# A change to a kernel

A Trainium2 kernel in raw Bass. Each change is traced through the code before it is run; then its result is given, and at the end why.

## The inputs

From the reference program:

~~~python
kernel_name = 'mk_audio_tower_d1_tok_audfeat512_r4_164f15'
~~~

The reference program's inputs, by name, type and shape:

~~~text
x: float32 [64, 512, 128]
L0_tok_W0: float32 [128, 1024]
L0_tok_b0: float32 [128]
L0_tok_pos0: float32 [1, 127, 128]
L0_tok_W1: float32 [128, 2048]
L0_tok_b1: float32 [128]
L0_tok_pos1: float32 [1, 63, 128]
L0_tok_W2: float32 [128, 4096]
L0_tok_b2: float32 [128]
L0_tok_pos2: float32 [1, 31, 128]
L0_tok_scale_emb: float32 [3, 128]
L0_attn_W_qkv: float32 [128, 1536]
L0_attn_W_out: float32 [512, 128]
L0_attn_b_out: float32 [128]
L0_ffn_gate_w: float32 [8, 128]
L0_ffn_gate_b: float32 [8]
L0_ffn_sw1: float32 [2, 512, 128]
L0_ffn_sb1: float32 [2, 512]
L0_ffn_sw2: float32 [2, 128, 512]
L0_ffn_sb2: float32 [2, 128]
L0_ffn_rw1: float32 [8, 512, 128]
L0_ffn_rb1: float32 [8, 512]
L0_ffn_rw2: float32 [8, 128, 512]
L0_ffn_rb2: float32 [8, 128]
~~~

## The kernel

This version passes the check below. Parts that the changes do not touch are left out, as marked.

~~~python
from contextlib import ExitStack
import concourse.bass as bass
from concourse import mybir
F32 = mybir.dt.float32
F32R = mybir.dt.float32r
I32 = mybir.dt.int32
ACT = mybir.ActivationFunctionType
ALU = mybir.AluOpType
AX = mybir.AxisListType
P = 128
PATCH = (8, 16, 32)
CTX = 512
NTOK = tuple((CTX - p) // (p // 2) + 1 for p in PATCH)
TOFF = (0, NTOK[0], NTOK[0] + NTOK[1])
T = sum(NTOK)
TP = T + 1
NB = 2
NT = NB * TP
IC = TP // 2
NI = (IC, T - IC)
BATCH = 64
G = BATCH // NB
HEADS, DH = 8, 64
HALF = HEADS // 2 * P
NEXP, NSH = 8, 2
FF = 512
FB = FF // P
BLOCKS = (NSH + NEXP) * FB
EPS = 1e-5
# ... lines 30 to 34 left out
CW = 2 * XB
WCH = 1024
LAG = 3
SLOTS = BLOCKS + LAG
UNITS = NB * HEADS
# ... lines 40 to 61 stand in the diff
        self.f, self.h, self.n = f, h, n
        self.nf, self.nh, self.nn = nf, nh, nn
        self.g, self.i = g, i
    def at(self, count, f=0, h=0, n=0):
        static = self.nf * f + self.nh * h + self.nn * n + count
        if self.i is None:
            return static
        return self.i * (f * self.f + h * self.h + n * self.n) + static
# ... lines 70 to 78 left out
def wait(eng, sem, value):
    if not isinstance(value, int) or value > 0:
        eng.wait_ge(sem, value)
def attention_and_experts(nc, run, newton):
    pass
def build(nc, xT, w0T, w1T, w2T, posT, b0, b1, b2, seT, wqkT, wvT, woutT, b_out,
          gateT, gate_b, ew, eb1, sb2T, rb2, out):
    hs = nc.dram_tensor("h_scratch", (G, P, NT), F32, kind="Internal").ap()
    with ExitStack() as keep:
        def sbuf(name, shape, dt=F32, ctx=keep):
            return ctx.enter_context(nc.sbuf_tensor(name, shape, dt))
        def sem(name):
            return keep.enter_context(nc.semaphore(name))
        banks = [keep.enter_context(nc.psum_tensor(f"bank{i}", [P, 512], F32)) for i in range(8)]
# ... lines 93 to 102 left out
        sb2_sum = sbuf("sb2_sum", [P, 1])
        ident = sbuf("ident", [P, P])
        id8 = sbuf("id8", [NEXP, NEXP], F32R)
        mean_w = sbuf("mean_w", [P, P])
# ... lines 107 to 112 left out
        flag = sbuf("flag", [1, 1], I32)
        with ExitStack() as first:
# ... lines 115 to 154 left out
            with nc.Block() as block:
# ... lines 156 to 235 left out
                def _(dve):
# ... lines 237 to 255 left out
                    for c, (kind, a, q) in enumerate(chunks):
# ... lines 257 to 261 left out
                        nc.vector.tensor_tensor(dst, raw[c % 2][:, 0:n], hi.bitcast(F32),
                                                ALU.subtract).then_inc(lo_done, 1)
                    def low(k, par):
                        for q in range(4):
                            dve.wait_ge(hi_done, chunk_no(k, q) + 1)
                            cols = slice(q * CW, (q + 1) * CW)
                            nc.vector.tensor_tensor(x_lo[par][:, cols], raw[q % 2][:], x_hi[par][:, cols].bitcast(F32),
                                                    ALU.subtract).then_inc(lo_done, 1)
                    def bank_out(k, par, use, dst_b, nb, s, width):
# ... lines 271 to 274 left out
                        nc.vector.tensor_tensor(stage[par][:, dst_b:dst_b + nb, off:off + n], src, add,
                                                ALU.add).then_inc(emb_out, 1)
                    def outs(k, par, wait_store):
                        if wait_store is not None:
# ... lines 279 to 296 left out
                def _(pe):
                    pe.wait_ge(small, 13 * 16)
                    for half in range(2):
                        for j in range(HEADS // 2):
                            h = half * HEADS // 2 + j
                            last = nc.tensor.matmul(banks[half][:, j * P:(j + 1) * P], wv_raw[:, h * P:(h + 1) * P],
                                                    wo_raw[:, h * P:(h + 1) * P], start=True, stop=True)
                        last.then_inc(fold_done, 1)
                    def products(out_ap, s, j, par, b0_, nb, n, first_, last_):
# ... lines 306 to 309 left out
                        cols = slice(j * P, (j + 1) * P)
# ... lines 311 to 313 left out
                    def step(k, par, cold=False):
# ... lines 315 to 318 left out
                        for use, s, b0_, nb in ((0, 0, 0, 4), (1, 0, 4, 4), (2, 1, 0, SB), (3, 2, 0, SB)):
# ... lines 320 to 325 left out
                            for j in range(PATCH[s]):
                                last = products(o, s, j, par, b0_, nb, n, j == 0, j == PATCH[s] - 1)
                            last.then_inc(emb_done, 1)
# ... lines 329 to 331 left out
                        step(i * 2 + 2, 0)
                        step(i * 2 + 3, 1)
        with ExitStack() as second:
            def sb2_(name, shape, dt=F32):
# ... lines 336 to 346 stand in the diff
            qk_lo = {(w, r): sb2_(f"{w}_lo{r}", [P, NT], F32R) for w in "qk" for r in range(2)}
            v_hi = sb2_("v_hi", [IC, NB, 2, 2 * HALF], F32R)
            v_lo = sb2_("v_lo", [IC, NB, 2, 2 * HALF], F32R)
            a = [sb2_(f"a{r}", [IC, 2, TP]) for r in range(2)]
            at_hi = [sb2_(f"at_hi{r}", [IC, 2, TP], F32R) for r in range(2)]
            at_lo = [sb2_(f"at_lo{r}", [IC, 2, TP], F32R) for r in range(2)]
            g_hi = [sb2_(f"g_hi{r}", [P, NT], F32R) for r in range(3)]
            g_lo = [sb2_(f"g_lo{r}", [P, NT], F32R) for r in range(3)]
            h_next, h_res, h2, acc = (sb2_(n, [P, NT]) for n in ("h_next", "h_res", "h2", "acc"))
            xc, sq = sb2_("xc", [P, NT]), sb2_("sq", [P, NT])
# ... lines 357 to 362 left out
            ve, rs = sb2_("ve", [IC, 4]), sb2_("rs", [IC, 4])
            lg, ex, pr, cw = (sb2_(n, [IC, 4, NEXP]) for n in ("lg", "ex", "pr", "cw"))
            lmax, lsum, lrec = (sb2_(n, [IC, 4]) for n in ("lmax", "lsum", "lrec"))
            bigger = sb2_("bigger", [IC, 4, NEXP * NEXP])
            pairs = sb2_("pairs", [IC, 4, NEXP * NEXP])
            s_col, s_row, rank = (sb2_(n, [IC, 4, NEXP]) for n in ("s_col", "s_row", "rank"))
            zero_row = sb2_("zero_row", [IC, T])
            nsum, ncnt, nrec = (sb2_(n, [IC, 2]) for n in ("nsum", "ncnt", "nrec"))
# ... lines 371 to 381 stand in the diff
            res_loaded = sem("res_loaded")
# ... lines 383 to 389 stand in the diff
            ln1_rs, ln2_rs = sem("ln1_rs"), sem("ln2_rs")
            x1_done, x2_done = sem("x1_done"), sem("x2_done")
            ln2_pe = sem("ln2_pe")
            z_done = sem("z_done")
# ... lines 394 to 401 left out
            h2_done = sem("h2_done")
            up_done = sem("up_done")
            gelu_done = sem("gelu_done")
            g_hi_done = sem("g_hi_done")
            g_lo_done = sem("g_lo_done")
            dn_done = sem("dn_done")
            comb_done = sem("comb_done")
            acc_done = sem("acc_done")
# ... lines 410 to 415 left out
            flag_done = sem("flag_done")
            worst_done = sem("worst_done")
            HAS_HI = ("q", "k", "v", "cwT")
            def hi_uses(body):
                n = {p: sum(x[2] == p and x[0] in HAS_HI for v in SHARED.values() for x in v) for p in "fhn"}
                return n
# ... lines 422 to 427 stand in the diff
                k = khi = 0
                found = []
                for t in sorted(SHARED):
                    for what, arg, part in SHARED[t]:
                        if {"f": body.f, "h": body.h, "n": body.n}[part]:
                            if t == s:
                                found.append((k, khi, what, arg))
# ... lines 435 to 440 stand in the diff
                emit(Body(0, 1, 1, nb, nb, nb + 1, 0), newton)
                emit(Body(1, 1, 1, nb, nb + 1, nb + 2, 1), newton)
                with eng.Fori(0, G - 3) as i:
# ... lines 444 to 449 stand in the diff
                with eng.Else():
                    eng.nop()
            def sp_body(sp, body, newton):
                if body.n:
                    wait(sp, ln1_xc, body.at(0, n=1))
                    sp.dma_start(h_next[:], hs[body.g + 1]).then_inc(next_loaded, 16)
# ... lines 456 to 461 stand in the diff
            def three(out_ap, s_hi, s_lo, m_hi, m_lo, start=True, stop=True, share=False):
                kw = {"skip_group_check": True} if share else {}
                nc.tensor.matmul(out_ap, s_hi, m_hi, start=start, stop=False, **kw)
                nc.tensor.matmul(out_ap, s_hi, m_lo, start=False, stop=False, **kw)
                return nc.tensor.matmul(out_ap, s_lo, m_hi, start=False, stop=stop, **kw)
            def ln_product(pe, bank, what, src):
                if what == "mean":
                    return nc.tensor.matmul(bank[:, 0:NT], mean_w[:], src[:], start=True, stop=True)
                for c in range(4):
                    cols = slice(c * IC, (c + 1) * IC)
                    if what == "var":
                        last = nc.tensor.matmul(bank[0:IC, c:c + 1], sq[:, cols], mean_w[:, 0:1],
                                                start=True, stop=True)
                    else:
                        last = nc.tensor.matmul(bank[:, cols], rs[:, c:c + 1].broadcast_to([IC, P]),
# ... lines 477 to 483 stand in the diff
                        cols = slice(c * IC, (c + 1) * IC)
                        last = three(sh[0:IC, c * NEXP:(c + 1) * NEXP], x2_hi[:, cols], x2_lo[:, cols],
                                     gate_hi[:], gate_lo[:])
                elif what == "cwT":
                    pe.wait_ge(cw_done, body.at(1, f=1))
                    for c in range(4):
                        last = nc.tensor.transpose(sh[0:NEXP, c * IC:(c + 1) * IC], cw[:, c, :], ident[0:IC, 0:IC])
                elif what == "cwB":
                    sel = id8[:, arg:arg + 1].broadcast_to([NEXP, P])
                    nc.tensor.matmul(sh[:, 0:NT], sel, cwT_hi[:], start=True, stop=False)
                    last = nc.tensor.matmul(sh[:, 0:NT], sel, cwT_lo[:], start=False, stop=True)
                elif what in "qk":
                    cols = slice((what == "k") * 512 + arg * P, (what == "k") * 512 + (arg + 1) * P)
                    last = three(sh[:, 0:NT], wqk_hi[:, cols], wqk_lo[:, cols], x1_hi[:], x1_lo[:])
                elif what == "v":
                    b, c, half = arg
# ... lines 500 to 505 stand in the diff
                    elif what == "var":
                        pe.wait_ge(ln1_sq, body.at(1, n=1))
                    else:
                        pe.wait_ge(ln1_rs, body.at(1, n=1))
                    last = ln_product(pe, sh, what, h_next)
                last.then_inc(sh_done, 1)
            def pe_body(pe, body, newton):
                for s in range(SLOTS):
                    if body.f and 0 <= s - LAG < BLOCKS:
                        d = s - LAG
                        e, fb = divmod(d, FB)
                        cols = slice(e * WCH + 512 + fb * P, e * WCH + 512 + (fb + 1) * P)
                        if (d % FB == 0 and e != 1):
                            wait(pe, comb_done, body.at(max(e - 1, 0), f=9))
                        pe.wait_ge(g_lo_done, body.at(d + 1, f=BLOCKS))
# ... lines 521 to 537 stand in the diff
                        r, rows = p % 2, slice(j * DH, (j + 1) * DH)
# ... lines 539 to 552 stand in the diff
                        pe.wait_ge(relu_done, body.at(u + 1, h=UNITS))
                        for jc in range(2):
                            for c in range(2):
                                last = nc.tensor.transpose(
                                    at[0:NI[jc], jc * TP + c * IC:jc * TP + c * IC + NI[c]],
                                    a[u % 2][0:NI[c], c, jc * IC:jc * IC + NI[jc]], ident[0:NI[c], 0:NI[c]])
                        last.then_inc(at_done, 1)
                    u = values_at(s)
                    if body.h and u is not None:
                        p, b, j = head_of(u)
                        cols = slice((2 * p + j) * P, (2 * p + j + 1) * P)
                        pe.wait_ge(at_lo_done, body.at(u + 1, h=UNITS))
                        if u == 0:
                            wait(pe, h2_done, body.at(0, h=1))
                        for jc in range(2):
                            n = NI[jc]
                            last = three(y[:, b * TP:(b + 1) * TP], v_hi[0:n, b, jc, cols], v_lo[0:n, b, jc, cols],
                                         at_hi[u % 2][0:n, jc, :], at_lo[u % 2][0:n, jc, :],
                                         start=u == 0 and jc == 0, stop=p == 3 and j == 1 and jc == 1, share=True)
                        if u == UNITS - 1:
# ... lines 573 to 581 stand in the diff
                        ln_product(pe, z[0], what, h2).then_inc(ln2_pe, 1)
# ... lines 583 to 588 stand in the diff
                        b, c, half = arg
                        dst, src = v_hi[:, b, c, half * HALF:(half + 1) * HALF], sh[0:IC, :]
                    elif what == "cwT":
                        dst, src = cwT_hi[:], sh[0:NEXP, 0:NT]
                    else:
                        dst, src = qk_hi[what, arg % 2][:], sh[:, 0:NT]
# ... lines 595 to 616 stand in the diff
                    if body.h and u is not None:
                        act.wait_ge(ntau_done, body.at(u + 1, h=UNITS))
                        for c in range(2):
                            last = nc.scalar.activation(a[u % 2][0:NI[c], c, 0:T], z[u % 2][0:NI[c], c * TP:c * TP + T],
                                                        ACT.Relu, bias=ntau[u % 2][0:NI[c], c:c + 1])
                        last.then_inc(relu_done, 1)
                    u = transposes_at(s)
                    if body.h and u is not None:
# ... lines 625 to 656 stand in the diff
                    if what == "v":
# ... lines 658 to 679 stand in the diff
                    nc.vector.tensor_tensor(lg[:], lg[:], lmax[:].unsqueeze(2).broadcast_to([IC, 4, NEXP]),
                                            ALU.subtract).then_inc(lg_done, 1)
# ... lines 682 to 699 stand in the diff
                dve.drain()
                nc.vector.reciprocal(lrec[:], lsum[:])
                dve.drain()
                nc.vector.tensor_tensor(pr[:], ex[:], lrec[:].unsqueeze(2).broadcast_to([IC, 4, NEXP]),
                                        ALU.mult)
                dve.drain()
# ... lines 706 to 709 left out
            def top2(dve, body):
# ... lines 711 to 713 left out
                dve.drain()
                nc.vector.tensor_tensor(rank[:], s_col[:], s_row[:], ALU.subtract)
                dve.drain()
                nc.vector.tensor_tensor(rank[:], rank[:], e_index[:].rearrange("p (c e) -> p c e", c=4), ALU.add)
                dve.drain()
                nc.vector.scalar_tensor_tensor(out=cw[:], in0=rank[:], scalar=1.5, in1=pr[:],
                                               op0=ALU.is_lt, op1=ALU.mult).then_inc(cw_done, 1)
            def threshold(dve, body, u, newton):
                zu, cd = z[u % 2], cand[u % 2]
                def own(n):
                    dve.wait_ge(z_read, body.at(3 * u + n, h=3 * UNITS))
                wait(dve, over_done, body.at(u - 1, h=UNITS))
                dve.wait_ge(z_done, body.at(u + 1, h=UNITS))
# ... lines 727 to 729 left out
                dve.drain()
# ... lines 731 to 733 left out
                dve.drain()
                for c in range(2):
                    last = nc.vector.max(cd[0:NI[c], c, 8:16], z_rest[c][0:NI[c], :])
                last.then_inc(z_read, 1)
                own(1)
                nc.vector.tensor_tensor_scan(sums[:], seg[:], cd[:].rearrange("p c r -> p (c r)"), 0.0,
                                             ALU.mult, ALU.add).then_inc(z_read, 1)
                own(2)
                nc.vector.scalar_tensor_tensor(out=taus[:], in0=sums[:], scalar=-1.0, in1=rinv[:],
                                               op0=ALU.add, op1=ALU.mult).then_inc(z_read, 1)
# ... lines 744 to 746 left out
                if newton:
                    dve.drain()
                    with dve.Fori(0, NEWTON) as _:
                        for c in range(2):
# ... lines 751 to 753 left out
                            dve.drain()
                            nc.vector.tensor_reduce(nsum[0:n, c:c + 1], z_rest[c][0:n, :], AX.X, ALU.add)
                            dve.drain()
                            nc.vector.tensor_scalar(z_rest[c][0:n, :], z_rest[c][0:n, :], 0.0, None, ALU.is_gt)
                            dve.drain()
                            nc.vector.tensor_reduce(ncnt[0:n, c:c + 1], z_rest[c][0:n, :], AX.X, ALU.add)
                            dve.drain()
                            nc.vector.reciprocal(nrec[0:n, c:c + 1], ncnt[0:n, c:c + 1])
                            dve.drain()
                            nc.vector.scalar_tensor_tensor(out=nsum[0:n, c:c + 1], in0=nsum[0:n, c:c + 1], scalar=-1.0,
                                                           in1=nrec[0:n, c:c + 1], op0=ALU.add, op1=ALU.mult)
                            dve.drain()
                            nc.vector.tensor_tensor(nt, nt, nsum[0:n, c:c + 1], ALU.subtract)
                            dve.drain()
                    i = nc.vector.tensor_copy(nrec[0:1, 0:1], nrec[0:1, 0:1])
# ... lines 769 to 774 stand in the diff
                    u = scores_at(s)
                    if body.h and u is not None:
                        threshold(dve, body, u, newton)
                    u = transposes_at(s)
                    if body.h and u is not None:
# ... lines 780 to 796 stand in the diff
                            dve.drain()
# ... lines 798 to 830 stand in the diff
                    u = scores_at(s - 1)
                    if body.h and u is not None:
                        pool.wait_ge(ntau_done, body.at(u + 1, h=UNITS))
                        nc.gpsimd.tensor_tensor(over[:], cand[u % 2][:, :, 15], ntau[u % 2][:], ALU.add).then_inc(over_done, 1)
                        pool.drain()
                        nc.gpsimd.tensor_scalar(over[:], over[:], 0.0, None, ALU.is_gt)
                        pool.drain()
                        nc.gpsimd.tensor_tensor(worst[:], worst[:], over[:], ALU.add)
                        pool.drain()
                    for _, _, what, _ in uses(body, s):
                        if what == "var":
                            pool.wait_ge(ln1_ve, body.at(1, n=1))
                            nc.gpsimd.tensor_tensor(rs[:], ve[:], mhalf[:], ALU.pow).then_inc(ln1_rs, 1)
                    if body.h and LN2.get(s) == "var":
                        pool.wait_ge(ln2_ve, body.at(1, h=1))
                        nc.gpsimd.tensor_tensor(rs[:], ve[:], mhalf[:], ALU.pow).then_inc(ln2_rs, 1)
                    if body.f and s >= 14 and (s - 14) % 4 == 0 and (s - 14) // 4 < NEXP:
                        e = (s - 14) // 4
                        pool.wait_ge(comb_done, body.at(e + 2, f=9))
                        nc.gpsimd.tensor_tensor(acc[:], acc[:], tmp[e % 2], ALU.add).then_inc(acc_done, 1)
            with nc.Block() as block:
                @block.sync
                def _(sp):
                    bodies(sp, lambda b, nw: sp_body(sp, b, nw), 0, False)
                    sp.wait_ge(out_stored, 16 * G)
                    sp.wait_ge(flag_done, 1)
                    rows = sp.value_load(flag[0:1, 0:1])
                    either(sp, rows, lambda: (bodies(sp, lambda b, nw: sp_body(sp, b, nw), 1, True),
# ... lines 859 to 888 stand in the diff
                    pool.wait_ge(flag_done, 1)
                    rows = pool.value_load(flag[0:1, 0:1])
                    either(pool, rows, lambda: bodies(pool, lambda b, nw: pool_body(pool, b, nw), 1, True))
                @block.vector
                def _(dve):
# ... lines 894 to 899 left out
                    dve.drain()
                    nc.vector.memset(nrec[:], 1.0).then_inc(ready, 1)
                    bodies(dve, lambda b, nw: dve_body(dve, b, nw), 0, False)
                    dve.wait_ge(worst_done, 1)
# ... lines 904 to 921 stand in the diff
                    rows = pe.value_load(flag[0:1, 0:1])
                    either(pe, rows, lambda: bodies(pe, lambda b, nw: pe_body(pe, b, nw), 1, True))
def kernel(x, L0_tok_W0, L0_tok_b0, L0_tok_pos0, L0_tok_W1, L0_tok_b1, L0_tok_pos1, L0_tok_W2, L0_tok_b2,
# ... lines 925 to 966 left out
    for name, v in ins.items():
        v = np.ascontiguousarray(v)
        arrays[f"in_{name}"] = v
        args.append(nc.dram_tensor(f"in_{name}", v.shape, mybir.dt.from_np(v.dtype), kind="ExternalInput").ap())
# ... lines 971 to 975 left out
~~~

## The check

Each version is built for the chip and then run in the instruction-level simulator with its race detector on. The run must end, and the outputs must be finite and agree with the reference within bounds. A version can fail by a data race, a semaphore race, a deadlock, NaN or inf, wrong values, a read of memory that it has not written, or a refusal by the build. The simulator fills memory that was never written with NaN and refuses most reads of bytes that still belong to an earlier tile.

## Change 1, to the kernel above

~~~diff
--- before.py
+++ after.py
@@ -40,22 +40,26 @@
 NEWTON = 24
 def head_of(u):
     return u // 4, (u // 2) % 2, u % 2
+def unit_at(s, first):
+    return (s - first) // 2 if (s - first) % 2 == 0 and 0 <= (s - first) // 2 < UNITS else None
 def scores_at(s):
-    return (s - 1) // 2 if s % 2 and 0 <= (s - 1) // 2 < UNITS else None
+    return unit_at(s, 0)
 def transposes_at(s):
-    return (s - 3) // 2 if s % 2 and 0 <= (s - 3) // 2 < UNITS else None
+    return unit_at(s, 2)
 def values_at(s):
-    return (s - 4) // 2 if s % 2 == 0 and 0 <= (s - 4) // 2 < UNITS else None
-SHARED = {0: [("logits", 0, "f")], 3: [("cwT", 0, "f")],
-          8: [("q", 2, "h")], 10: [("k", 2, "h")], 16: [("q", 3, "h")], 18: [("k", 3, "h")],
-          11: [("mean", 0, "n")], 14: [("var", 0, "n")], 19: [("spread", 0, "n")],
-          22: [("v", (0, 0, 0), "n")], 23: [("v", (0, 1, 0), "n")], 24: [("q", 0, "n")],
+    return unit_at(s, 5)
+OUT_AT = 36
+SHARED = {1: [("logits", 0, "f")], 6: [("cwT", 0, "f")],
+          7: [("q", 2, "h")], 8: [("k", 2, "h")], 15: [("q", 3, "h")], 16: [("k", 3, "h")],
+          10: [("mean", 0, "n")], 12: [("var", 0, "n")], 18: [("spread", 0, "n")],
+          22: [("v", (0, 0, 0), "n")], 23: [("q", 0, "n")], 24: [("v", (0, 1, 0), "n")],
           26: [("v", (1, 0, 0), "n")], 27: [("v", (1, 1, 0), "n")], 28: [("k", 0, "n")],
-          35: [("v", (0, 0, 1), "n")], 36: [("q", 1, "n")], 37: [("v", (0, 1, 1), "n")],
-          38: [("k", 1, "n")], 41: [("v", (1, 0, 1), "n")], 42: [("v", (1, 1, 1), "n")]}
+          32: [("q", 1, "n")], 34: [("k", 1, "n")],
+          36: [("v", (0, 0, 1), "n")], 38: [("v", (0, 1, 1), "n")],
+          37: [("mean2", 0, "h")], 40: [("v", (1, 0, 1), "n")], 42: [("v", (1, 1, 1), "n")]}
 for _e in range(NEXP):
-    SHARED.setdefault(5 + 4 * _e, []).append(("cwB", _e, "f"))
-LN2 = {36: "mean", 38: "var", 40: "spread"}
+    SHARED.setdefault(9 + 4 * _e, []).append(("cwB", _e, "f"))
+LN2 = {39: "var", 41: "spread"}
 N_SHARED = {k: sum(x[2] == k for v in SHARED.values() for x in v) for k in "fhn"}
 class Body:
     def __init__(self, f, h, n, nf, nh, nn, g, i=None):
@@ -336,11 +340,11 @@
                 return sbuf(name, shape, dt, second)
             NE = (NSH + NEXP)
             ew_hi, ew_lo = sb2_("ew_hi", [P, NE * WCH], F32R), sb2_("ew_lo", [P, NE * WCH], F32R)
-            rings = sb2_("rings", [P, 7 * NT])
-            cwB = [rings[:, i * NT:(i + 1) * NT] for i in range(3)]
-            g_raw = [rings[:, (3 + i) * NT:(4 + i) * NT] for i in range(2)]
-            tmp = [rings[:, (5 + i) * NT:(6 + i) * NT] for i in range(2)]
-            wst = [rings[:, i * WCH:(i + 1) * WCH] for i in range(3)]
+            rings = sb2_("rings", [P, 6 * NT])
+            cwB = [rings[:, i * NT:(i + 1) * NT] for i in range(2)]
+            g_raw = [rings[:, (2 + i) * NT:(3 + i) * NT] for i in range(2)]
+            tmp = [rings[:, (4 + i) * NT:(5 + i) * NT] for i in range(2)]
+            wst = [rings[:, i * WCH:(i + 1) * WCH] for i in range(2)]
             x1_hi, x1_lo = sb2_("x1_hi", [P, NT], F32R), sb2_("x1_lo", [P, NT], F32R)
             x2_hi, x2_lo = sb2_("x2_hi", [P, NT], F32R), sb2_("x2_lo", [P, NT], F32R)
             qk_hi = {(w, r): sb2_(f"{w}_hi{r}", [P, NT], F32R) for w in "qk" for r in range(2)}
@@ -371,11 +375,11 @@
             z = banks[0:2]
             at = banks[2]
             y = banks[3]
-            sh = banks[4]
-            up = banks[5:7]
+            shb = banks[4:6]
+            up = banks[6]
             dn = banks[7]
             ready = sem("ready")
-            w_loaded = [sem(f"w_loaded{i}") for i in range(3)]
+            w_loaded = [sem(f"w_loaded{i}") for i in range(2)]
             w_hi_done = sem("w_hi_done")
             w_lo_done = sem("w_lo_done")
             next_loaded = sem("next_loaded")
@@ -383,7 +387,7 @@
             out_stored = sem("out_stored")
             sh_done = sem("sh_done")
             sh_hi = sem("sh_hi")
-            sh_free = sem("sh_free")
+            sh_free = [sem("sh_free0"), sem("sh_free1")]
             ln1_xc, ln2_xc = sem("ln1_xc"), sem("ln2_xc")
             ln1_sq, ln2_sq = sem("ln1_sq"), sem("ln2_sq")
             ln1_ve, ln2_ve = sem("ln1_ve"), sem("ln2_ve")
@@ -422,6 +426,14 @@
             N_HI = hi_uses(None)
             def sh_at(body, n):
                 return body.at(n, f=N_SHARED["f"], h=N_SHARED["h"], n=N_SHARED["n"])
+            def sh_bank(body, k):
+                assert body.i is None or sum(N_SHARED.values()) % 2 == 0
+                return (body.nf * N_SHARED["f"] + body.nh * N_SHARED["h"] + body.nn * N_SHARED["n"] + k) % 2
+            def sh_turn(body, k):
+                static = body.nf * N_SHARED["f"] + body.nh * N_SHARED["h"] + body.nn * N_SHARED["n"] + k
+                return static // 2 if body.i is None else body.i * (sum(N_SHARED.values()) // 2) + static // 2
+            def wait_read(eng, body, k):
+                eng.wait_ge(sh_free[sh_bank(body, k)], sh_turn(body, k) + 1)
             def sh_hi_at(body, n):
                 return body.at(n, f=N_HI["f"], h=N_HI["h"], n=N_HI["n"])
             def uses(body, s):
@@ -435,6 +447,8 @@
                             k += 1
                             khi += what in HAS_HI
                 return found
+            def use_of(body, what, arg):
+                return next(k for t in SHARED for k, _, w, a_ in uses(body, t) if (w, a_) == (what, arg))
             def bodies(eng, emit, base, newton):
                 nb = base * G
                 emit(Body(0, 0, 1, nb, nb, nb, -1), newton)
@@ -444,6 +458,8 @@
                     emit(Body(1, 1, 1, nb + 1, nb + 2, nb + 3, i + 2, i), newton)
                 emit(Body(1, 1, 0, nb + G - 2, nb + G - 1, nb + G, G - 1), newton)
                 emit(Body(1, 0, 0, nb + G - 1, nb + G, nb + G, G), newton)
+            def loads_weights(body):
+                return isinstance(body.nh, int) and body.nh == 0 and body.h
             def either(eng, flag_reg, general):
                 with eng.If(flag_reg > 0):
                     general()
@@ -456,6 +472,10 @@
                 if body.h:
                     wait(sp, h2_done, body.at(0, h=1))
                     sp.dma_start(h_res[:], hs[body.g]).then_inc(res_loaded, 16)
+                if loads_weights(body):
+                    for e in range(NE):
+                        wait(sp, w_lo_done, e - 1)
+                        sp.dma_start(wst[e % 2], ew[e]).then_inc(w_loaded[e % 2], 16)
                 if body.f:
                     sp.wait_ge(acc_done, body.at(8, f=8))
                     sp.dma_start(out[body.g - 1], acc[:]).then_inc(out_stored, 16)
@@ -477,7 +497,8 @@
                                                 ident[0:IC, 0:IC], start=True, stop=True)
                 return last
             def pe_shared(pe, body, k, what, arg):
-                wait(pe, sh_free, sh_at(body, k))
+                sh = shb[sh_bank(body, k)]
+                wait(pe, sh_free[sh_bank(body, k)], sh_turn(body, k))
                 if what == "logits":
                     pe.wait_ge(x2_done, body.at(1, f=1))
                     for c in range(4):
@@ -500,6 +521,9 @@
                     rows = slice(b * TP + c * IC, b * TP + (c + 1) * IC)
                     cols = slice(half * HALF, (half + 1) * HALF)
                     last = three(sh[0:IC, :], x1_hi[:, rows], x1_lo[:, rows], wvo_hi[:, cols], wvo_lo[:, cols])
+                elif what == "mean2":
+                    pe.wait_ge(h2_done, body.at(1, h=1))
+                    last = ln_product(pe, sh, "mean", h2)
                 else:
                     if what == "mean":
                         pe.wait_ge(next_loaded, body.at(1, n=1) * 16)
@@ -521,17 +545,10 @@
                         last = three(dn[:, 0:NT], ew_hi[:, cols], ew_lo[:, cols], g_hi[d % 3][:], g_lo[d % 3][:],
                                      start=fb == 0 and e != 1, stop=fb == FB - 1 and e > 1)
                         if e == 1 and fb == FB - 1:
-                            pe.wait_ge(sh_free, sh_at(body, 2))
+                            wait_read(pe, body, use_of(body, "cwT", 0))
                             last = three(dn[:, 0:NT], rb2_hi[:], rb2_lo[:], cwT_hi[:], cwT_lo[:], start=False)
                         if fb == FB - 1 and e >= 1:
                             last.then_inc(dn_done, 1)
-                    if body.f and s < BLOCKS:
-                        e, fb = divmod(s, FB)
-                        cols = slice(e * WCH + fb * P, e * WCH + (fb + 1) * P)
-                        if s == 0:
-                            pe.wait_ge(x2_done, body.at(1, f=1))
-                        wait(pe, gelu_done, body.at(s - 1, f=BLOCKS))
-                        three(up[s % 2][:, 0:NT], ew_hi[:, cols], ew_lo[:, cols], x2_hi[:], x2_lo[:]).then_inc(up_done, 1)
                     u = scores_at(s)
                     if body.h and u is not None:
                         p, b, j = head_of(u)
@@ -539,14 +556,27 @@
                         wait(pe, relu_done, body.at(u - 1, h=UNITS))
                         if u == 0:
                             wait(pe, x2_done, body.at(0, h=1))
-                        pe.wait_ge(sh_free, sh_at(body, 0 if p < 2 else next(
-                            k for t in SHARED for k, _, w, g_ in uses(body, t) if (w, g_) == ("k", p)) + 1))
+                        for w in "qk":
+                            if p >= 2:
+                                wait_read(pe, body, use_of(body, w, p))
+                        if p < 2:
+                            for k in range(2):
+                                wait(pe, sh_free[sh_bank(body, k)], sh_turn(body, k))
                         for c in range(2):
                             q0 = b * TP + c * IC
                             last = three(z[u % 2][0:NI[c], c * TP:(c + 1) * TP],
                                          qk_hi["q", r][rows, q0:q0 + NI[c]], qk_lo["q", r][rows, q0:q0 + NI[c]],
                                          qk_hi["k", r][rows, b * TP:(b + 1) * TP], qk_lo["k", r][rows, b * TP:(b + 1) * TP])
                         last.then_inc(z_done, 1)
+                    if body.f and s < BLOCKS:
+                        e, fb = divmod(s, FB)
+                        cols = slice(e * WCH + fb * P, e * WCH + (fb + 1) * P)
+                        if s == 0:
+                            pe.wait_ge(x2_done, body.at(1, f=1))
+                            if body.i is None and body.nf == 0:
+                                pe.wait_ge(w_lo_done, NE)
+                        wait(pe, gelu_done, body.at(s, f=BLOCKS))
+                        three(up[:, 0:NT], ew_hi[:, cols], ew_lo[:, cols], x2_hi[:], x2_lo[:]).then_inc(up_done, 1)
                     u = transposes_at(s)
                     if body.h and u is not None:
                         wait(pe, at_lo_done, body.at(u, h=UNITS))
@@ -573,9 +603,7 @@
                             last.then_inc(y_done, 1)
                     if body.h and s in LN2:
                         what = LN2[s]
-                        if what == "mean":
-                            pe.wait_ge(h2_done, body.at(1, h=1))
-                        elif what == "var":
+                        if what == "var":
                             pe.wait_ge(ln2_sq, body.at(1, h=1))
                         else:
                             pe.wait_ge(ln2_rs, body.at(1, h=1))
@@ -583,6 +611,7 @@
                     for k, _, what, arg in uses(body, s):
                         pe_shared(pe, body, k, what, arg)
             def act_shared(act, body, k, khi, what, arg):
+                sh = shb[sh_bank(body, k)]
                 if what in HAS_HI:
                     act.wait_ge(sh_done, sh_at(body, k + 1))
                     if what == "v":
@@ -595,22 +624,25 @@
                     nc.scalar.activation(dst, src, ACT.Copy,
                                          scale=DH ** -0.5 if what == "q" else 1.0).then_inc(sh_hi, 1)
                 elif what == "cwB":
-                    wait(act, comb_done, body.at(arg - 1, f=9))
+                    wait(act, comb_done, body.at(arg, f=9))
                     act.wait_ge(sh_done, sh_at(body, k + 1))
-                    nc.scalar.activation(cwB[arg % 3], sh[:, 0:NT], ACT.Copy).then_inc(sh_free, 1)
-                elif what == "var":
-                    pass
+                    nc.scalar.activation(cwB[arg % 2], sh[:, 0:NT], ACT.Copy).then_inc(sh_free[sh_bank(body, k)], 1)
+                elif what == "mean2":
+                    act.wait_ge(ln2_xc, body.at(1, h=1))
+                    nc.scalar.activation(sq[:], xc[:], ACT.Square).then_inc(ln2_sq, 1)
                 elif what == "mean":
                     act.wait_ge(ln1_xc, body.at(1, n=1))
                     nc.scalar.activation(sq[:], xc[:], ACT.Square).then_inc(ln1_sq, 1)
             def act_body(act, body, newton):
                 for s in range(SLOTS):
+                    if loads_weights(body) and s % 4 == 3 and s // 4 < NE:
+                        act_weights(act, s // 4)
                     if body.f and s < BLOCKS:
                         wait(act, g_lo_done, body.at(s - 1, f=BLOCKS))
                         act.wait_ge(up_done, body.at(s + 1, f=BLOCKS))
-                        nc.scalar.activation(g_raw[s % 2], up[s % 2][:, 0:NT], ACT.Gelu,
+                        nc.scalar.activation(g_raw[s % 2], up[:, 0:NT], ACT.Gelu,
                                              bias=up_bias[:, s:s + 1]).then_inc(gelu_done, 1)
-                    if body.f and s == 1:
+                    if body.f and s == 2:
                         act.wait_ge(lg_done, body.at(1, f=1))
                         nc.scalar.activation(ex[:], lg[:], ACT.Exp).then_inc(ex_done, 1)
                     u = scores_at(s - 1)
@@ -625,32 +657,18 @@
                         act.wait_ge(at_done, body.at(u + 1, h=UNITS))
                         nc.scalar.activation(at_hi[u % 2][:, :, 0:T], at[0:IC, 0:NT].rearrange("p (c t) -> p c t", c=2)[:, :, 0:T],
                                              ACT.Copy).then_inc(at_hi_done, 1)
-                    if body.h and LN2.get(s) == "mean":
-                        act.wait_ge(ln2_xc, body.at(1, h=1))
-                        nc.scalar.activation(sq[:], xc[:], ACT.Square).then_inc(ln2_sq, 1)
                     for k, khi, what, arg in uses(body, s):
                         act_shared(act, body, k, khi, what, arg)
-            def act_weights(act):
-                for e in range(NE):
-                    act.wait_ge(w_loaded[e % 3], 16 * (e // 3 + 1))
-                    nc.scalar.activation(ew_hi[:, e * WCH:(e + 1) * WCH], wst[e % 3], ACT.Copy).then_inc(w_hi_done, 1)
-            def ln_dve(dve, bank, what, src, xc_sem, ve_sem, x_hi_, x_lo_, done, n, x_sem, pe_sem_wait, free):
-                pe_sem_wait()
-                if what == "mean":
-                    i = nc.vector.tensor_tensor(xc[:], src[:], bank[:, 0:NT], ALU.subtract)
-                    i.then_inc(xc_sem, 1)
-                elif what == "var":
-                    i = nc.vector.tensor_scalar(ve[:], bank[0:IC, 0:4], EPS, None, ALU.add)
-                    i.then_inc(ve_sem, 1)
-                else:
-                    nc.vector.tensor_tensor(xc[:], xc[:], bank[:, 0:NT], ALU.mult)
-                    dve.drain()
-                    nc.vector.tensor_copy(x_hi_[:], xc[:])
-                    dve.drain()
-                    i = nc.vector.tensor_tensor(x_lo_[:], xc[:], x_hi_[:].bitcast(F32), ALU.subtract)
-                    i.then_inc(x_sem, 1)
-                return i
+            def act_weights(act, e):
+                act.wait_ge(w_loaded[e % 2], 16 * (e // 2 + 1))
+                nc.scalar.activation(ew_hi[:, e * WCH:(e + 1) * WCH], wst[e % 2], ACT.Copy).then_inc(w_hi_done, 1)
+            def pool_weights(pool, e):
+                pool.wait_ge(w_hi_done, e + 1)
+                nc.gpsimd.tensor_tensor(ew_lo[:, e * WCH:(e + 1) * WCH], wst[e % 2],
+                                        ew_hi[:, e * WCH:(e + 1) * WCH].bitcast(F32),
+                                        ALU.subtract).then_inc(w_lo_done, 1)
             def dve_shared(dve, body, k, khi, what, arg):
+                sh = shb[sh_bank(body, k)]
                 done = sh_at(body, k + 1)
                 if what in HAS_HI:
                     dve.wait_ge(sh_hi, sh_hi_at(body, khi + 1))
@@ -658,22 +676,22 @@
                         b, c, half = arg
                         cols = slice(half * HALF, (half + 1) * HALF)
                         nc.vector.tensor_tensor(v_lo[:, b, c, cols], sh[0:IC, :], v_hi[:, b, c, cols].bitcast(F32),
-                                                ALU.subtract).then_inc(sh_free, 1)
+                                                ALU.subtract).then_inc(sh_free[sh_bank(body, k)], 1)
                     elif what == "q":
                         nc.vector.scalar_tensor_tensor(
                             out=qk_lo["q", arg % 2][:], in0=sh[:, 0:NT], scalar=DH ** -0.5,
-                            in1=qk_hi["q", arg % 2][:].bitcast(F32), op0=ALU.mult, op1=ALU.subtract).then_inc(sh_free, 1)
+                            in1=qk_hi["q", arg % 2][:].bitcast(F32), op0=ALU.mult, op1=ALU.subtract).then_inc(sh_free[sh_bank(body, k)], 1)
                     elif what == "k":
                         nc.vector.tensor_tensor(qk_lo["k", arg % 2][:], sh[:, 0:NT], qk_hi["k", arg % 2][:].bitcast(F32),
-                                                ALU.subtract).then_inc(sh_free, 1)
+                                                ALU.subtract).then_inc(sh_free[sh_bank(body, k)], 1)
                     else:
                         nc.vector.tensor_tensor(cwT_lo[:], sh[0:NEXP, 0:NT], cwT_hi[:].bitcast(F32),
-                                                ALU.subtract).then_inc(sh_free, 1)
+                                                ALU.subtract).then_inc(sh_free[sh_bank(body, k)], 1)
                 elif what == "logits":
                     dve.wait_ge(sh_done, done)
                     nc.vector.tensor_tensor(lg[:], sh[0:IC, 0:4 * NEXP].rearrange("p (c e) -> p c e", c=4),
                                             gb[0:IC, :].unsqueeze(1).broadcast_to([IC, 4, NEXP]),
-                                            ALU.add).then_inc(sh_free, 1)
+                                            ALU.add).then_inc(sh_free[sh_bank(body, k)], 1)
                     dve.drain()
                     nc.vector.tensor_reduce(lmax[:], lg[:], AX.X, ALU.max)
                     dve.drain()
@@ -682,18 +700,22 @@
                 elif what == "mean":
                     dve.wait_ge(sh_done, done)
                     nc.vector.tensor_tensor(xc[:], h_next[:], sh[:, 0:NT], ALU.subtract).then_inc(ln1_xc, 1)
-                    nc.vector.drain().then_inc(sh_free, 1)
+                    nc.vector.drain().then_inc(sh_free[sh_bank(body, k)], 1)
+                elif what == "mean2":
+                    dve.wait_ge(sh_done, done)
+                    nc.vector.tensor_tensor(xc[:], h2[:], sh[:, 0:NT], ALU.subtract).then_inc(ln2_xc, 1)
+                    nc.vector.drain().then_inc(sh_free[sh_bank(body, k)], 1)
                 elif what == "var":
                     dve.wait_ge(sh_done, done)
                     nc.vector.tensor_scalar(ve[:], sh[0:IC, 0:4], EPS, None, ALU.add).then_inc(ln1_ve, 1)
-                    nc.vector.drain().then_inc(sh_free, 1)
+                    nc.vector.drain().then_inc(sh_free[sh_bank(body, k)], 1)
                 elif what == "spread":
                     dve.wait_ge(sh_done, done)
                     nc.vector.tensor_tensor(xc[:], xc[:], sh[:, 0:NT], ALU.mult)
                     dve.drain()
                     nc.vector.tensor_copy(x1_hi[:], xc[:])
                     dve.drain()
-                    nc.vector.tensor_tensor(x1_lo[:], xc[:], x1_hi[:].bitcast(F32), ALU.subtract).then_inc(sh_free, 1)
+                    nc.vector.tensor_tensor(x1_lo[:], xc[:], x1_hi[:].bitcast(F32), ALU.subtract).then_inc(sh_free[sh_bank(body, k)], 1)
             def softmax(dve, body):
                 dve.wait_ge(ex_done, body.at(1, f=1))
                 nc.vector.tensor_reduce(lsum[:], ex[:], AX.X, ALU.add)
@@ -769,6 +791,19 @@
                 i.then_inc(ntau_done, 1)
             def dve_body(dve, body, newton):
                 for s in range(SLOTS + 1):
+                    if body.f and s >= 10 and (s - 10) % 4 == 0 and (s - 10) // 4 <= NEXP:
+                        c = (s - 10) // 4
+                        if c == 0:
+                            wait(dve, out_stored, body.at(0, f=1) * 16)
+                            dve.wait_ge(dn_done, body.at(1, f=9))
+                            nc.vector.scalar_tensor_tensor(out=acc[:], in0=dn[:, 0:NT], scalar=sb2_sum[:], in1=h2[:],
+                                                           op0=ALU.add, op1=ALU.add).then_inc(comb_done, 1)
+                        else:
+                            e = c - 1
+                            wait_read(dve, body, use_of(body, "cwB", e))
+                            wait(dve, acc_done, body.at(e - 1, f=8))
+                            dve.wait_ge(dn_done, body.at(c + 1, f=9))
+                            nc.vector.tensor_tensor(tmp[e % 2], dn[:, 0:NT], cwB[e % 2], ALU.mult).then_inc(comb_done, 1)
                     if body.f and s < BLOCKS:
                         dve.wait_ge(gelu_done, body.at(s + 1, f=BLOCKS))
                         nc.vector.tensor_copy(g_hi[s % 3][:], g_raw[s % 2]).then_inc(g_hi_done, 1)
@@ -780,17 +815,14 @@
                         dve.wait_ge(at_hi_done, body.at(u + 1, h=UNITS))
                         nc.vector.tensor_tensor(at_lo[u % 2][:, :, 0:T], at[0:IC, 0:NT].rearrange("p (c t) -> p c t", c=2)[:, :, 0:T],
                                                 at_hi[u % 2][:, :, 0:T].bitcast(F32), ALU.subtract).then_inc(at_lo_done, 1)
-                    if body.h and s == 35:
+                    if body.h and s == OUT_AT:
                         dve.wait_ge(res_loaded, body.at(1, h=1) * 16)
                         dve.wait_ge(y_done, body.at(1, h=1))
                         nc.vector.scalar_tensor_tensor(out=h2[:], in0=y[:, 0:NT], scalar=bo[:], in1=h_res[:],
                                                        op0=ALU.add, op1=ALU.add).then_inc(h2_done, 1)
                     if body.h and s in LN2:
-                        done = body.at({"mean": 1, "var": 2, "spread": 3}[LN2[s]], h=3)
-                        dve.wait_ge(ln2_pe, done)
-                        if LN2[s] == "mean":
-                            nc.vector.tensor_tensor(xc[:], h2[:], z[0][:, 0:NT], ALU.subtract).then_inc(ln2_xc, 1)
-                        elif LN2[s] == "var":
+                        dve.wait_ge(ln2_pe, body.at({"var": 1, "spread": 2}[LN2[s]], h=2))
+                        if LN2[s] == "var":
                             nc.vector.tensor_scalar(ve[:], z[0][0:IC, 0:4], EPS, None, ALU.add).then_inc(ln2_ve, 1)
                         else:
                             nc.vector.tensor_tensor(xc[:], xc[:], z[0][:, 0:NT], ALU.mult)
@@ -798,33 +830,21 @@
                             nc.vector.tensor_copy(x2_hi[:], xc[:])
                             dve.drain()
                             nc.vector.tensor_tensor(x2_lo[:], xc[:], x2_hi[:].bitcast(F32), ALU.subtract).then_inc(x2_done, 1)
-                    if body.f and s == 1:
+                    if body.f and s == 3:
                         softmax(dve, body)
-                    if body.f and s == 2:
+                    if body.f and s == 5:
                         top2(dve, body)
-                    if body.f and s >= 10 and (s - 10) % 4 == 0 and (s - 10) // 4 <= NEXP:
-                        c = (s - 10) // 4
-                        if c == 0:
-                            wait(dve, out_stored, body.at(0, f=1) * 16)
-                            dve.wait_ge(dn_done, body.at(1, f=9))
-                            nc.vector.scalar_tensor_tensor(out=acc[:], in0=dn[:, 0:NT], scalar=sb2_sum[:], in1=h2[:],
-                                                           op0=ALU.add, op1=ALU.add).then_inc(comb_done, 1)
-                        else:
-                            e = c - 1
-                            cwb_use = next(k for t in SHARED for k, _, w, g_ in uses(body, t) if (w, g_) == ("cwB", e))
-                            dve.wait_ge(sh_free, sh_at(body, cwb_use + 1))
-                            wait(dve, acc_done, body.at(e - 1, f=8))
-                            dve.wait_ge(dn_done, body.at(c + 1, f=9))
-                            nc.vector.tensor_tensor(tmp[e % 2], dn[:, 0:NT], cwB[e % 3], ALU.mult).then_inc(comb_done, 1)
                     for k, khi, what, arg in uses(body, s):
                         dve_shared(dve, body, k, khi, what, arg)
             def pool_body(pool, body, newton):
                 for s in range(SLOTS + 1):
+                    if loads_weights(body) and s % 4 == 3 and s // 4 < NE:
+                        pool_weights(pool, s // 4)
                     if body.f and s < BLOCKS:
                         pool.wait_ge(g_hi_done, body.at(s + 1, f=BLOCKS))
                         nc.gpsimd.tensor_tensor(g_lo[s % 3][:], g_raw[s % 2], g_hi[s % 3][:].bitcast(F32),
                                                 ALU.subtract).then_inc(g_lo_done, 1)
-                    if body.f and s == 2:
+                    if body.f and s == 4:
                         pool.wait_ge(bigger_done, body.at(1, f=1))
                         nc.gpsimd.tensor_tensor(pairs[:], bigger[:], later[:].unsqueeze(1).broadcast_to([IC, 4, NEXP * NEXP]),
                                                 ALU.mult).then_inc(pairs_done, 1)
@@ -859,30 +879,13 @@
                                               sp.wait_ge(out_stored, 32 * G)))
                 @block.scalar
                 def _(act):
-                    for e in range(NE):
-                        if e >= 3:
-                            act.wait_ge(w_lo_done, e - 2)
-                        act.dma_start(wst[e % 3], ew[e]).then_inc(w_loaded[e % 3], 16)
-                        if e >= 2:
-                            act.wait_ge(w_loaded[(e - 2) % 3], 16 * ((e - 2) // 3 + 1))
-                            nc.scalar.activation(ew_hi[:, (e - 2) * WCH:(e - 1) * WCH], wst[(e - 2) % 3],
-                                                 ACT.Copy).then_inc(w_hi_done, 1)
-                    for e in (NE - 2, NE - 1):
-                        act.wait_ge(w_loaded[e % 3], 16 * (e // 3 + 1))
-                        nc.scalar.activation(ew_hi[:, e * WCH:(e + 1) * WCH], wst[e % 3], ACT.Copy).then_inc(w_hi_done, 1)
                     act.wait_ge(ready, 1)
-                    act.wait_ge(w_lo_done, NE)
                     bodies(act, lambda b, nw: act_body(act, b, nw), 0, False)
                     act.wait_ge(flag_done, 1)
                     rows = act.value_load(flag[0:1, 0:1])
                     either(act, rows, lambda: bodies(act, lambda b, nw: act_body(act, b, nw), 1, True))
                 @block.gpsimd
                 def _(pool):
-                    for e in range(NE):
-                        pool.wait_ge(w_hi_done, e + 1)
-                        nc.gpsimd.tensor_tensor(ew_lo[:, e * WCH:(e + 1) * WCH], wst[e % 3],
-                                                ew_hi[:, e * WCH:(e + 1) * WCH].bitcast(F32),
-                                                ALU.subtract).then_inc(w_lo_done, 1)
                     pool.wait_ge(ready, 1)
                     bodies(pool, lambda b, nw: pool_body(pool, b, nw), 0, False)
                     pool.drain().then_inc(worst_done, 1)
@@ -904,18 +907,17 @@
                     nc.vector.tensor_scalar(nsum[:], worst[:], 0.0, None, ALU.is_gt)
                     nc.vector.drain().then_inc(flag_sum, 1)
                     dve.wait_ge(flag_sum, 2)
-                    nc.vector.tensor_copy(flag[:], sh[0:1, 0:1]).then_inc(flag_done, 1)
+                    nc.vector.tensor_copy(flag[:], shb[0][0:1, 0:1]).then_inc(flag_done, 1)
                     dve.wait_ge(flag_done, 1)
                     rows = dve.value_load(flag[0:1, 0:1])
                     either(dve, rows, lambda: bodies(dve, lambda b, nw: dve_body(dve, b, nw), 1, True))
                 @block.tensor
                 def _(pe):
                     pe.wait_ge(ready, 1)
-                    pe.wait_ge(w_lo_done, NE)
                     bodies(pe, lambda b, nw: pe_body(pe, b, nw), 0, False)
                     pe.wait_ge(flag_sum, 1)
                     for c in range(2):
-                        last = nc.tensor.matmul(sh[0:1, 0:1], nsum[0:NI[c], c:c + 1], mean_w[0:NI[c], 0:1],
+                        last = nc.tensor.matmul(shb[0][0:1, 0:1], nsum[0:NI[c], c:c + 1], mean_w[0:NI[c], 0:1],
                                                 start=c == 0, stop=c == 1)
                     last.then_inc(flag_sum, 1)
                     pe.wait_ge(flag_done, 1)
~~~

### Trace

1. The hunks in order.
 - Slot functions: scores at even s, transposes at 2+2u, values at 5+2u. `SHARED` is re-slotted, `mean2` joins it, and `LN2` is cut to var and spread.
 - `rings` goes from 7 to 6 `NT` columns; `cwB` and `wst` have two entries.
 - PSUM: `shb = banks[4:6]` (two banks), `up = banks[6]` (one).
 - `sh_free` becomes two semaphores, with helpers `sh_bank`, `sh_turn`, `wait_read`, `use_of`.
 - Weights are now loaded by SP, ACT and Pool inside the first h body; the PE and ACT start-up waits on `w_lo_done` go.
 - `pe_shared` waits on its own bank's semaphore only. Scores, `up`, cwT and cwB waits are rewritten.
 - DVE: comb moves to the top of the slot; softmax and top2 move to slots 3 and 5. The flag matmul uses `shb[0]`.

2. Constants. NTOK = 127, 63, 31, so T = 221, TP = 222, NT = 444, IC = 111, BLOCKS = 40, SLOTS = 43, UNITS = 16. Shared uses: f has 10 (logits, cwT, eight cwB), h has 5, n has 15 (mean, var, spread, eight v, four q/k). The sum is 30, so the assertion in `sh_bank` holds, and each bank takes 15 turns per loop trip.

3. Can increments of `sh_free[b]` from ACT (cwB) and DVE (the rest) meet a wait out of order? Use number N goes to bank N % 2 at turn N // 2. PE waits for `sh_turn` before it writes that bank, so turn t+1 cannot be posted before turn t. The two engines alternate under that chain, and the semaphore itself is sound.

4. `rings` holds 6*444 = 2664 columns, and two `wst` entries need 2048. `wst` overlays cwB, g_raw and tmp, but loading falls in the body with `body.h` and nh = 0, where f = 0. The first f body has PE wait `w_lo_done, NE` before `up`, and every later rings user follows gelu or dn. Pool subtracts after `w_hi_done`, and SP reuses an entry after `w_lo_done >= e - 1`, so that ring closes.

5. The single `up` bank: `wait(pe, gelu_done, body.at(s, f=BLOCKS))` means the gelu of slot s-1 has read it. ACT's gelu at s waits `up_done` s+1. No cycle there.

6. cwB in two entries: ACT at arg waits `comb_done` arg, which is comb c = arg-1, the reader of cwB[arg-2]. For arg = 2, slot 17 waits DVE slot 14; for arg = 7, slot 37 waits DVE slot 34. Comb c at DVE slot 10+4c waits dn_done c+1, from PE slot 10+4c. The last, c = 8 at slot 42, takes d = 39. These meet.

7. q/k rings: q2 at PE slot 7 follows scores u = 0..3 at slots 0..6; q3 at 15 follows u = 4..7; q0 at 23 follows u = 8..11 (16..22); q1 at 32 follows u = 12..15 (24..30). The Trainium skill's tensor engine page states that matmuls start and complete in program order, so `sh_done` covers those reads. v half 1 at 36 follows the last values matmul at 35.

8. LN2: `mean2` at 37 waits `h2_done`, which DVE posts at slot 36 after y_done from slot 35. `xc` and `sq` are free, since LN1 ended at slot 18. z[0] for var at 39 follows ACT's relu of unit 14. Closed.

9. Producer waits that used to hide inside `wait(pe, sh_free, sh_at(body, k))`. The old line waited for every earlier shared use. The new one waits for earlier uses of the same bank. Which consumer relied on the old breadth? 41 text DVE posts only `sh_free[sh_bank(body, k)]` when x1_lo is done.

10. Full body by hand, uses numbered: logits 0, cwT 1, q2 2, k2 3, cwB0 4, mean 5, var 6, cwB1 7, q3 8, k3 9, cwB2 10, spread 11, cwB3 12, v(0,0,0) 13. Spread 11 and v 13 share a parity, so v waits for spread's turn. Later uses of x1 follow it on PE. The steady loop is covered.

11. First body, `Body(0, 0, 1, nb, nb, nb, -1)` with nb = 0: only n uses, mean 0 (bank 0), var 1 (bank 1), spread 2 (bank 0), v(0,0,0) 3 (bank 1). For v: `sh_turn` = 3 // 2 = 1 on `sh_free[1]`, which var's DVE drain has already met, because spread's `ln1_rs` lies downstream of `ln1_ve`. Spread will post `sh_free[0]` to 2, and nothing in v waits on that.

12. Is some other PE wait between slots 18 and 22 a cover? With f = 0 and h = 0, the down, scores, up, transposes, values and LN2 branches are all skipped. PE issues the four spread matmuls with `sh_done`, then at once the v product reading `x1_hi` and `x1_lo`. DVE at that point waits for `sh_done` = 3, then multiplies, drains, copies to `x1_hi`, drains, subtracts into `x1_lo`. The Trainium skill's overview says engines run in parallel and are ordered only through semaphores. No semaphore orders the x1 write before this read. Use 4, q0 in bank 0, does wait turn 2, which is spread, but it comes after the v read.

13. The second body (f = 0) has q2 0, k2 1, mean 2, var 3, q3 4, k3 5, spread 6, v 7, again opposite parity. There PE slot 22 transposes wait at_lo of unit 9, a DVE slot 20 product, which orders it incidentally.

14. The same loss for cwT: `cwB` reads cwT_hi and cwT_lo. In `Body(1, 0, 0)` the uses are logits 0, cwT 1, cwB0 2; cwB0 waits only for logits' bank. PE slot 9 waits reach back to g_lo of slot 6, whose DVE g_hi precedes cwT_lo. That is a second, possible race near the end.

15. Weighing. Step 11 is met first, in the opening body, on every schedule: the read of x1 by v(0,0,0) and the DVE writes have no ordering edge. Since x1 has not been written by then, the early read might also bring NaN or unwritten bytes, but the unordered pair is what the race detector is to see. The forecast is a data race on `x1_hi`/`x1_lo` between PE and DVE.

Verdict before the run: it fails with a data race (chance of passing: 4 in 100).

### Result

The version read memory that it had not written, or went out of bounds.

~~~text
RuntimeError: Attempt to read data for sbuf tensor x1_hi (id: 53) accessed memory that's potentially conflicting with
  - x_lo0 (line 93, 
~~~

## Trying a fix

Step 12 found this fault: the first body's `v` matmul reads `x1_hi` before DVE writes it. The message names `x1_hi` (id: 53), whose bytes the simulator still counts as `x_lo0`'s (line 93); it is cut there. Step 14's unordered `cwT` read is the same slip and is mended too.

~~~diff
--- before.py
+++ after.py
@@ -512,4 +512,6 @@
                 elif what == "cwB":
                     sel = id8[:, arg:arg + 1].broadcast_to([NEXP, P])
+                    if arg == 0:
+                        wait_read(pe, body, use_of(body, "cwT", 0))
                     nc.tensor.matmul(sh[:, 0:NT], sel, cwT_hi[:], start=True, stop=False)
                     last = nc.tensor.matmul(sh[:, 0:NT], sel, cwT_lo[:], start=False, stop=True)
@@ -520,4 +522,6 @@
                     b, c, half = arg
                     rows = slice(b * TP + c * IC, b * TP + (c + 1) * IC)
+                    if arg == (0, 0, 0):
+                        wait_read(pe, body, use_of(body, "spread", 0))
                     cols = slice(half * HALF, (half + 1) * HALF)
                     last = three(sh[0:IC, :], x1_hi[:, rows], x1_lo[:, rows], wvo_hi[:, cols], wvo_lo[:, cols])
~~~

PE now waits at slot 22 for DVE's slot 18 spread and at slot 9 for DVE's slot 6 `cwT`, so neither wait closes a cycle. The later v, q, k and cwB uses follow on PE. Further increments of either bank's semaphore follow the counted ones through the turns, so no semaphore race is expected. The main risk is a second fault hidden behind the early stop, in the weight loading or in a left-out line. Chance of passing: 82 in 100.

The patched version passed the check.

The run confirms the two waits together, on the simulator alone (the patched version was not run on a chip). The patch cures the fault. No run tested the `cwT` wait alone, so its need rests on the code. The overlap that the waits take away, of PE's first `v` product with DVE's work on spread and of the first `cwB` with the write of `cwT_lo`, is the fault itself. The two banks and their semaphores stay. The printed code shows no other place to mend.

## Why change 1 failed

The rule that decides comes from the code and the Trainium skill's architecture page: engines synchronise only through semaphores. Before the change, `wait(pe, sh_free, sh_at(body, k))` counted all earlier shared uses, spread and `cwT` among them, so the readers needed no wait of their own. A chip could be harmed too, since nothing keeps the matmul from multiplying stale bytes.

The trace in hindsight. Steps 11 and 12 reached the cause with correct numbers. One reason in step 11 does not hold: `ln1_ve` is posted by the `tensor_scalar`, before the drain that posts `sh_free[1]`, so `ln1_rs` does not show that v's wait is already met. That changes nothing, since the wait counts var's use and not spread's. The slip that made the forecast wrong is in step 15. It allowed that the early read "might also bring NaN or unwritten bytes", yet forecast a data race because "the unordered pair is what the race detector is to see". It assumed, unchecked, that the race would be reported first. In the first body `x1_hi` has no earlier contents: it is allocated under `second`, after `with ExitStack() as first:` in the build, and its only printed writer is `nc.vector.tensor_copy(x1_hi[:], xc[:])`, still behind the spread wait. The check refuses most reads of bytes that belong to an earlier tile, so that refusal fits step 12 and that rule.

Step 14's second fault, `cwB` reading `cwT_lo` in `Body(1, 0, 0, ...)`, holds in the printed code, but the failing run stopped before it. The patched version orders that read with `wait_read(pe, body, use_of(body, "cwT", 0))`; no run had the first wait without this one.

To carry over. When one counting semaphore is split per bank, list the consumers whose data was ordered only by the old, wider wait, and recount the uses in every kind of body, the short prologue and epilogue ones included. If the unordered read can come before the first write of its buffer, the run may stop at the refusal of bytes that belong to an earlier tile, or meet NaN, before any race is reported.
